# A change to a kernel

A Trainium2 kernel in Tile for eight cores. Each change is traced through the code before it is run; then its result is given, and at the end why.

## The inputs

From the reference program:

~~~python
kernel_name = 'mk_xattn_ffn_d1_seqx_r4_647808'
~~~

The reference program's inputs, by name, type and shape, before any split over the cores:

~~~text
x: bfloat16 [64, 128, 256]
ctx_1024: bfloat16 [64, 128, 256]
L0_xattn_igate_w: bfloat16 [8, 768]
L0_xattn_igate_b: bfloat16 [8]
L0_xattn_fgate_w: bfloat16 [8, 768]
L0_xattn_fgate_b: bfloat16 [8]
L0_xattn_ln_scale: bfloat16 [256]
L0_ffn_w1: bfloat16 [1024, 256]
L0_ffn_conv_w: bfloat16 [1024, 1, 3]
L0_ffn_conv_b: bfloat16 [1024]
L0_ffn_w2: bfloat16 [256, 1024]
~~~

## The kernel

This version passes the check below. Parts that the changes do not touch are left out, as marked.

~~~python
import math
import ml_dtypes
import numpy as np
from concourse import bass, mybir
from concourse.libnrt import PhysicalAddress
from concourse.replica_groups import get_dma_mask_from_physical, logical_to_physical_core_id
AX = ("core_a", "core_b", "hbm")
BF = mybir.dt.bfloat16
F32 = mybir.dt.float32
F16 = mybir.dt.float16
I16 = mybir.dt.int16
ALU = mybir.AluOpType
# ... lines 13 to 17 left out
FB = 2
NP = NB // FB
NH = 8
DH = 32
D = 256
HID = 1024
MAGIC = 1536.0
ARRIVE = dict(xa0=2.3, ca0=2.7, cst=3.3, wgr=4.0, xa1=4.6, ca1=5.0, gbr=5.7, w1s=7.6, xa2=9.7, ca2=10.5, lnb=10.7, cwb=13.2, cbb=13.7, w2s=15.2)
def input_shard_spec():
    return {"x": (AX, None, None), "ctx_1024": (AX, None, None)}
RANK = [
    (110, 157, 163, 78, 53, 106, 101, 63, 152, 80, 108),
    (111, 18, 71, 3, 8, 41),
    (142, 119, 160, 172, 7, 102),
    (40, 43, 144, 166, 156, 103),
# ... lines 33 to 39 stand in the diff
    (137, 50, 49, 54, 52, 65, 47, 96, 109, 1),
    (77, 37, 122, 55),
    (165, 88, 143, 183, 57, 117, 99, 2, 136, 154),
    (162, 20, 51, 81),
    (169, 175, 62, 91, 115, 161, 97, 74),
    (184, 72, 76, 151, 182, 68, 123),
    (28, 66, 146, 121, 23, 148, 126, 86),
    (168, 64, 107, 174, 155, 130, 33),
    (139, 69, 135, 27, 22, 83, 104, 75),
    (61, 127, 15, 147, 5, 35, 85),
    (30, 45, 60, 94, 112, 67, 100, 58),
    (178, 19, 177, 14, 21, 133),
    (48, 10, 132, 46, 150, 56, 176, 39),
# ... lines 53 to 63 stand in the diff
        self.cap[t.name] = (tag or name, bufs)
# ... lines 65 to 76 stand in the diff
        dims = [tuple(d) for d in ap.ap]
        row = dims[0][0] * size
        p0, off = divmod(ap.offset * size, row)
        idx = np.array([off], np.int64)
        for step, n in dims[1:]:
            if step:
                idx = (idx[:, None] + np.arange(n) * step * size).ravel()
        m = np.zeros(row // 2, bool)
        m[idx // 2] = True
# ... lines 86 to 95 stand in the diff
            allv = list(a) + list(k.values())
            writes = [v for v in ([k["out"]] if "out" in k else [a[0]]) if is_ap(v)]
            if method == "tensor_tensor_reduce":
                writes.append(a[7])
            if k.get("accum_out") is not None:
                writes.append(k["accum_out"])
            reads = [v for v in allv if is_ap(v) and not any(v is w for w in writes)]
            dur = self._cost(key, method, a, k, writes, reads)
            if key == "T":
                rows, parts = reads[0].ap[0][1], writes[0].ap[0][1]
# ... lines 106 to 111 stand in the diff
        op.dur = dur
        i = len(self.ops)
        for ap, wr in [(v, False) for v in list(reads) + list(after)] + [(v, True) for v in writes]:
            name = ap.tensor.name
            if name not in self.cap:
                continue
            op.tiles.add(name)
            psum = ap.space == bass.MemoryType.PSUM
            p0, p1, m = self._region(ap)
            op.avail = max(op.avail, self.arrive.get(ap.tensor.source_name, 0.0))
            log = self.acc.setdefault(name, [])
# ... lines 123 to 139 stand in the diff
            self.ops[j].users.append(i)
        return op
    @staticmethod
    def _cost(key, method, a, k, writes, reads):
        n_of = lambda ap: int(np.prod([d[1] for d in ap.ap[1:]] or [1]))
        ins = [r for r in reads if n_of(r) > 1 or len(reads) == 1]
        n = max([n_of(writes[0])] + [n_of(r) for r in ins])
        small = [r for r in reads if n_of(r) == 1 and n > 1]
        psum = any(r.space == bass.MemoryType.PSUM for r in reads)
        two = lambda ap: mybir.dt.size(ap.dtype) == 2
        if key == "T":
            cols = n_of(writes[0])
# ... lines 152 to 164 stand in the diff
            return 0.068 + 0.0063 * n
        acc = 1
        if method in ("tensor_copy", "tensor_scalar"):
            if psum:
                acc = 2 if two(reads[0]) else 1
            else:
                acc = 4 if two(reads[0]) and two(writes[0]) else 2
        elif method == "tensor_tensor" and not psum and all(two(v) for v in [writes[0]] + ins) and all(v.ap[-1][0] for v in ins):
            acc = 2
        return (66 + n / acc) / 960 + 0.06 * len(small)
    def run(self, start, gate=()):
        ops = self.ops
        for i, o in enumerate(ops):
# ... lines 178 to 184 stand in the diff
        for i in range(len(ops)):
            stack = [i]
            while stack:
                o = ops[stack[-1]]
                todo = [u for u in o.users if ops[u].path < 0.0]
                if todo:
                    stack.extend(todo)
                else:
                    o.path = o.dur + max([ops[u].path for u in o.users] or [0.0])
                    stack.pop()
        left = [len(o.deps) for o in ops]
        tile_left, live, freed = {}, {}, {}
        for o in ops:
            for t in o.tiles:
                tile_left[t] = tile_left.get(t, 0) + 1
        ends = {}
        held = {}
        free = dict(start)
        ready = {e: [] for e in free}
        for i, o in enumerate(ops):
            if not left[i]:
                ready[o.eng].append(i)
        order, ticks, mode, table = [], {}, None, "E"
        while len(order) < len(ops):
            best = None
            for e, lst in ready.items():
                cand = []
# ... lines 212 to 218 stand in the diff
                            tag, cap = self.cap[name]
                            pool = live.setdefault(tag, [0.0] * cap)
                            if not pool:
                                ok = False
                                break
                            t = max(t, min(pool))
                    if ok:
                        cand.append((t, o.prio, -o.path, i))
                if cand:
                    t_min = min(c[0] for c in cand)
                    c = min((c for c in cand if c[0] <= t_min + 0.06), key=lambda c: (c[1], c[2], c[3]))
                    urgent = [d for d in cand if d[1] < c[1] and d[0] < t_min + 0.35 * ops[c[3]].dur]
                    if urgent:
                        c = min(urgent)
                    if best is None or c[0] < best[0]:
                        best = c
            assert best is not None, "the schedule ran out of buffers: %s" % {t: [n for n in held if self.cap[n][0] == t] for t, p in live.items() if not p}
            t, _, _, i = best
            o = ops[i]
            if o.cols:
# ... lines 239 to 247 stand in the diff
            free[o.eng] = o.t1
            ready[o.eng].remove(i)
            order.append(i)
            for name in o.tiles:
# ... lines 252 to 256 left out
                ends[name] = max(ends.get(name, 0.0), o.t1 + 0.1)
                if not tile_left[name]:
                    live[tag].append(ends[name])
            for u in o.users:
                left[u] -= 1
                if not left[u]:
                    ready[ops[u].eng].append(u)
        for i in order:
            ops[i].emit()
def kernel(tc, ins, outs):
# ... lines 267 to 272 stand in the diff
    head = np.array([4 * (n % 2) + 2 * (n // 4) + (n // 2) % 2 for n in range(NH)])
    maskh = (r[:, None] % 8 == head[None, :]).astype(np.float32)
    negm = np.where(r[:, None] <= r[None, :], 0.0, -1e30)
    cls = (r // 8) % 4
    sel = np.stack([cls == 3, cls < 2, (cls == 2) * 1.0 - (cls == 3) * 1.0, cls == 1, (cls > 1) * -1.0, (cls == 0) * 1.0 - (cls == 1) * 1.0], 1)
    c_all = nc.inline_tensor(np.concatenate([
        np.concatenate([np.eye(128), maskh, negm], 1).astype(bf),
        np.concatenate([np.eye(128), sel], 1).astype(np.float32).view(bf),
        np.eye(128).astype(np.float16).view(bf)], 1))
    cpool = tc.tile_pool(name="const", bufs=1)
    wpool = tc.tile_pool(name="work", bufs=2)
    ppool = tc.tile_pool(name="psum", bufs=2, space=bass.MemoryType.PSUM)
    dpool = tc.tile_pool(name="dram", bufs=1, space=bass.MemoryType.DRAM)
    with cpool as cp, wpool as wp, ppool as pp, dpool as dp:
        def aux(shape, dt, name):
            return plan.tile(pp, shape, dt, name=name, tag="aux", bufs=2)
        cst = plan.tile(cp, [128, 660], BF, name="cst")
        idb, mskh, neg = cst[:, 0:128], cst[:, 128:136], cst[:, 136:264]
# ... lines 291 to 297 left out
        cx = [ca[0][:], ca[1][:], ca[2][:, 0:FB], ca[2][:, FB:2 * FB]]
        xr = x[:, :, :].rearrange("b p d -> p b d")
        cr = ctx[:, :, :].rearrange("b p d -> p b d")
        wgr = plan.tile(cp, [64, 768], BF, name="wgr")
# ... lines 302 to 305 left out
        lnb = plan.tile(cp, [128, D], BF, name="lnb")
        cwd = dp.tile([3, HID], BF, name="cwd")
        cwb = plan.tile(cp, [128, 3, HID], BF, name="cwb")
        ld = nc.sync.dma_start
        def load(i, lo, hi):
# ... lines 311 to 314 left out
        for i, nm in enumerate(("igate", "fgate")):
# ... lines 316 to 318 left out
        for i, nm in enumerate(("igate", "fgate")):
            src = ins[f"L0_xattn_{nm}_b"][:].rearrange("(o n u) -> o n u", o=1, u=1).to_broadcast([16, 8, 1])
            ld(out=gbr[:, i:i + 1], in_=src)
        ld(out=w1s[:], in_=ins["L0_ffn_w1"][:, :].rearrange("(m p) d -> p m d", p=128))
        ld(out=cwd[:], in_=ins["L0_ffn_conv_w"][:, :, :].rearrange("h o j -> (o j) h"))
        load(2, 2 * FB, 4 * FB)
        ld(out=lnb[:], in_=ins["L0_xattn_ln_scale"][:].rearrange("(o n) -> o n", o=1).to_broadcast([128, D]))
        ld(out=cwb[:].rearrange("p j h -> p (j h)"), in_=cwd[:].rearrange("j h -> (j h)").rearrange("(o n) -> o n", o=1).to_broadcast([128, 3 * HID]))
        ld(out=cbb[:], in_=ins["L0_ffn_conv_b"][:].rearrange("(m p) -> p m", p=128))
        ld(out=w2s[:], in_=ins["L0_ffn_w2"][:, :].rearrange("(m p) d -> p m d", p=128))
        nc.scalar.preload_act_table_set("natural_log_exp_and_others")
        ones = plan.tile(cp, [128, 128], BF, name="ones")
        G.memset(ones[:], 1.0)
        onesf = plan.tile(cp, [128, 128], F32, name="onesf")
        G.memset(onesf[:], 1.0)
        mhalf = plan.tile(cp, [128, 2], F32, name="mhalf")
        G.memset(mhalf[:], -0.5)
        lnc = plan.tile(cp, [128, 1], F32, name="lnc")
        G.memset(lnc[:], 0.5 * math.log(DH))
        epsc = plan.tile(cp, [128, 1], F32, name="epsc")
# ... lines 339 to 344 stand in the diff
            G.memset(t[:, :, :, DH + 1:DH + 2], -1.0)
        xqTs = [plan.tile(cp, [128, 2, FB, 130], BF, name=f"xqT{g}") for g in range(NP)]
        for t in xqTs:
            G.memset(t[:, :, :, 0:1], 0.0)
            G.memset(t[:, :, :, 129:130], 0.0)
        cbf = plan.tile(cp, [128, 8], F32, name="cbf")
        wg = plan.tile(cp, [128, 6, 64], BF, name="wg")
        gbf = plan.tile(cp, [128, 2], F32, name="gbf")
        def gate_weights():
# ... lines 354 to 360 stand in the diff
        def ln1(g):
            h = {}
            def ctxt():
                pt = plan.tile(pp, [128, FB, 2, 128], BF, name="pt", tag="mm", bufs=2)
# ... lines 365 to 371 stand in the diff
                for f in range(FB):
                    V.bn_stats(st[:, f], xs[g][:, f])
                for f in range(FB):
                    V.bn_aggr(mv[:, f], st[:, f])
                rs = plan.tile(wp, [128, FB], F32, name="rs1", bufs=2)
                if g < 2:
                    S.activation(rs[:], mv[:, :, 1], ACT.Ln, bias=epsc[:])
                    S.activation(rs[:], rs[:], ACT.Exp, scale=-0.5)
                else:
                    G.tensor_scalar(rs[:], mv[:, :, 1], 1e-5, 0.0, op0=ALU.add, op1=ALU.add)
                    G.tensor_tensor(rs[:], rs[:], mhalf[:], op=ALU.pow)
                h["mv"], h["rs"] = mv, rs
            def apply():
                q = plan.tile(wp, [128, FB, D], BF, name="q", bufs=2)
                for f in range(FB):
                    V.tensor_scalar(q[:, f], xs[g][:, f], h["mv"][:, f, 0:1], h["rs"][:, f:f + 1], op0=ALU.subtract, op1=ALU.mult)
                h["q"] = q
            def trans():
                q = h["q"]
                pt = plan.tile(pp, [128, FB, 2, 128], BF, name="pt", tag="mm", bufs=2)
# ... lines 392 to 400 stand in the diff
        def gates(g):
            h = {}
            def c0():
                if g == 0:
                    V.tensor_copy(gbf[:], gbr[:])
                pz = aux([128, 2, 128], F32, "pz")
                for ty in (1, 0):
                    for k in range(6):
                        for bb in range(GB):
                            T.matmul(pz[32 * bb:32 * bb + 32, ty], lhsT=wg[:, k, 32 * ty:32 * ty + 32], rhs=(qT if k < 2 else kT)[g * 2 + bb // FB][:, bb % FB, k % 2], start=(k == 0), stop=(k == 5))
                ab = plan.tile(wp, [128, 128], F32, name="ab", bufs=2)
                S.activation(ab[:], pz[:, 1], ACT.Abs, bias=gbf[:, 1:2])
                S.activation(ab[:], ab[:], ACT.Exp, scale=-1.0)
                S.activation(ab[:], ab[:], ACT.Ln, bias=1.0)
                z0 = plan.tile(wp, [128, 128], F32, name="z0", bufs=2)
                V.tensor_scalar(z0[:], pz[:, 1], gbf[:, 1:2], 0.0, op0=ALU.add, op1=ALU.min)
                h.update(pz=pz, ab=ab, z0=z0)
            def c0b():
                pz, ab, z0 = h["pz"], h["ab"], h["z0"]
                cs = plan.tile(wp, [128, 128], F32, name="cs", bufs=2)
                V.tensor_tensor_scan(cs[:], z0[:], ab[:], 0.0, op0=ALU.add, op1=ALU.subtract)
                a = plan.tile(wp, [128, 128], F32, name="a", bufs=2)
                V.scalar_tensor_tensor(a[:], pz[:, 0], gbf[:, 0:1], cs[:], op0=ALU.add, op1=ALU.subtract)
                h.update(cs=cs, a=a)
            def c1():
                cs, a = h["cs"], h["a"]
                Mt = plan.tile(wp, [128, 128], F32, name="Mt", bufs=2)
                V.tensor_tensor_scan(Mt[:], a[:], a[:], -3.0e38, op0=ALU.max, op1=ALU.max)
                at = plan.tile(wp, [128, 128], F32, name="at", bufs=2)
                S.activation(at[:], a[:], ACT.Identity, scale=alp2, bias=bet2)
# ... lines 431 to 455 stand in the diff
                    for pd in pds:
                        T.matmul(pd[:], lhsT=idb, rhs=neg.unsqueeze(1).to_broadcast([128, 4, 128]), start=True, stop=False, after=[h["Lb"][:], h["Rm"][hf][:]])
                    for f, pd in enumerate(pds):
                        p0 = 32 * (2 * u + f)
                        T.matmul(pd[:], lhsT=h["Lb"][p0:p0 + 32], rhs=h["Rm"][hf][p0:p0 + 32], start=False, stop=True)
                    for f, pd in enumerate(pds):
                        S.activation(Dm[g * 2 + u][:, hf, :, f], pd[:].rearrange("p (i s) -> p i s", i=2), ACT.Exp)
# ... lines 463 to 465 left out
        W1 = plan.tile(cp, [128, 2, 3, HID], BF, name="W1")
        W2 = plan.tile(cp, [128, 8, D], BF, name="W2")
        def wmean(nm, w, u):
            def run():
                if u == 0:
                    mw[nm] = plan.tile(cp, [128, 2], F32, name=f"sa{nm}")
                junk = plan.tile(wp, [128, 1024], BF, name="junk", bufs=1)
                S.activation(junk[:], w[:].rearrange("p m d -> p (m d)")[:, 1024 * u:1024 * u + 1024], ACT.Abs, accum_out=mw[nm][:, u:u + 1])
            return run
        def wscale(nm):
            def run():
                sa = mw[nm]
                ps = aux([128, 1], F32, "ps")
                for u in range(2):
                    T.matmul(ps[:], lhsT=onesf[:], rhs=sa[:, u:u + 1], start=(u == 0), stop=(u == 1))
                m_ = plan.tile(cp, [128, 1], F32, name=f"mw{nm}")
                V.tensor_scalar(m_[:], ps[:], 1.0 / (HID * D), 1e-5, op0=ALU.mult, op1=ALU.max)
                mr = plan.tile(cp, [128, 1], F32, name=f"mr{nm}")
                V.reciprocal(mr[:], m_[:])
                mw[nm] = (m_, mr)
            return run
        def wtern(nm, w):
            def run():
                wt = plan.tile(wp, [128, 2048], F16, name="wt", bufs=1)
                V.tensor_scalar(wt[:], w[:].rearrange("p m d -> p (m d)"), mw[nm][1][:], MAGIC, op0=ALU.mult, op1=ALU.add)
                V.tensor_scalar(wt[:], wt[:], MAGIC - 1.0, MAGIC + 1.0, op0=ALU.max, op1=ALU.min)
                wts[nm] = wt
            return run
        w1T = plan.tile(cp, [128, 2, HID], BF, name="w1T")
        def w1trans(k):
            def run():
                wt = wts["1"][:].rearrange("p (m d) -> p m d", m=8)
                pt = plan.tile(pp, [128, 8, 128], F16, name="ptw", tag="mm", bufs=2)
                for m in range(8):
                    T.transpose(pt[:, m], wt[:, m, k * 128:(k + 1) * 128], idh)
                S.activation(w1T[:, k], pt[:].rearrange("p m h -> p (m h)"), ACT.Identity, bias=mag[:])
# ... lines 502 to 509 stand in the diff
                wt = wts["2"][:].rearrange("p (m d) -> p m d", m=2)
                pt = plan.tile(pp, [128, 4, 2, 128], F16, name="ptv", tag="mm", bufs=2)
                for kk in range(4):
                    k = half * 4 + kk
                    for m in range(2):
                        T.transpose(pt[:, kk, m], wt[:, m, k * 128:(k + 1) * 128], idh)
                S.activation(W2[:, half * 4:(half + 1) * 4], pt[:].rearrange("p k m d -> p k (m d)"), ACT.Identity, bias=mag[:])
            return run
        ys = [plan.tile(cp, [128, FB, D], BF, name=f"ys{g}") for g in range(NP)]
        x2s, mxs = {}, {}
        def attn(g, fast=False):
            h = {}
            def qkm(hf):
# ... lines 523 to 545 left out
            def norm():
# ... lines 547 to 551 left out
                for sg in range(2):
                    for f in range(FB):
                        other = en[b // GB][:, b % GB + f] if sg == 0 else den[:, f, :, 0]
                        V.scalar_tensor_tensor(den[:, f, :, 0], h["pn", f][:, :, DH + sg], eps, other, op0=ALU.add, op1=ALU.max)
                for f in range(FB):
                    V.reciprocal(den[:, f], den[:, f])
                if fast:
                    for f in range(FB):
                        V.tensor_tensor(hS[:, f], h["pn", f][:, :, 0:DH], den[:, f].to_broadcast([128, NH, DH]), op=ALU.mult)
# ... lines 561 to 564 left out
                for f in range(FB):
                    V.tensor_tensor_reduce(hS[:, f], h["pn", f][:, :, 0:DH], den[:, f].to_broadcast([128, NH, DH]), 1.0, 0.0, ALU.mult, ALU.add, sh[:, 0, f:f + 1])
                    S.activation(junk[:], hS[:, f].rearrange("p h e -> p (h e)"), ACT.Square, accum_out=sh[:, 1, f:f + 1])
            def stat():
                h["r"], h["nmr"] = moments(h["sh"], True)
            def apply():
# ... lines 571 to 577 stand in the diff
                mx = plan.tile(wp, [128, 2, FB], F32, name="mx", bufs=2)
                junk = plan.tile(wp, [128, D], BF, name="junk2", bufs=2)
                for f in range(FB):
                    V.tensor_tensor_reduce(x2[:, f], h["t"][:, f], xs[g][:, f], 1.0, 0.0, ALU.add, ALU.add, mx[:, 0, f:f + 1])
                    S.activation(junk[:], x2[:, f], ACT.Square, accum_out=mx[:, 1, f:f + 1])
                x2s[g], mxs[g] = x2, mx
            def fstat():
                h["mv"], h["r"] = bn_moments([h["hS"][:, f].rearrange("p h e -> p (h e)") for f in range(FB)])
            def fapply():
                t = plan.tile(wp, [128, FB, D], F32, name="t1", bufs=2)
                for f in range(FB):
                    V.scalar_tensor_tensor(t[:, f], h["hS"][:, f].rearrange("p h e -> p (h e)"), h["mv"][:, f, 0:1], lnb[:], op0=ALU.subtract, op1=ALU.mult)
                h["t"] = t
            def fresid():
                x2 = plan.tile(wp, [128, FB, D], F32, name="x2", bufs=4)
                for f in range(FB):
                    V.scalar_tensor_tensor(x2[:, f], h["t"][:, f], h["r"][:, f:f + 1], xs[g][:, f], op0=ALU.mult, op1=ALU.add)
# ... lines 595 to 608 left out
        def moments(s, full):
            nm = plan.tile(wp, [128, FB], F32, name="nm_", bufs=2)
# ... lines 611 to 614 left out
            V.tensor_tensor(q[:], nm[:], nm[:], op=ALU.mult)
            V.tensor_tensor(v[:], v[:], q[:], op=ALU.subtract)
            rr = plan.tile(wp, [128, FB], F32, name="r_", bufs=2)
            G.tensor_tensor(rr[:], v[:], mhalf[:], op=ALU.pow)
            if full:
                V.tensor_tensor(nm[:], nm[:], rr[:], op=ALU.mult)
            return rr, nm
        def quant(g, fast=False):
            h = {}
            def c0():
                c = plan.tile(wp, [128, FB, D], F32, name="c", bufs=2)
                h["am"] = plan.tile(wp, [128, FB], F32, name="amx", bufs=2)
                if fast:
                    mv, h["r"] = bn_moments([x2s[g][:, f] for f in range(FB)])
                    for f in range(FB):
                        V.tensor_scalar(c[:, f], x2s[g][:, f], mv[:, f, 0:1], None, op0=ALU.subtract)
# ... lines 631 to 637 stand in the diff
                rr = h["r"]
                d = plan.tile(wp, [128, 3, FB], F32, name="d_", bufs=2)
                V.tensor_tensor(d[:, 0], h["am"][:], rr[:], op=ALU.mult)
                V.tensor_scalar(d[:, 0], d[:, 0], 1e-5, 1.0 / 127.0, op0=ALU.max, op1=ALU.mult)
                V.reciprocal(d[:, 1], d[:, 0])
                V.tensor_tensor(d[:, 1], d[:, 1], rr[:], op=ALU.mult)
                V.tensor_scalar(d[:, 2], d[:, 0], mw["1"][0][:], None, op0=ALU.mult)
                h["d"] = d
            def c2():
                d = h["d"]
# ... lines 648 to 662 stand in the diff
            lo, hi = fs[0], fs[-1] + 1
            n = (hi - lo) * 128
            def tile(m):
                def run():
                    if m == 0 and lo == 0:
                        hss[g] = plan.tile(wp, [128, 8, FB * 128], BF, name="hs", bufs=2)
                    ph = plan.tile(pp, [128, n], F32, name="ph", tag="mm", bufs=2)
                    i = 0
                    for j in range(3):
                        for k in range(2):
                            T.matmul(ph[:], lhsT=W1[:, k, j, m * 128:(m + 1) * 128], rhs=xqTs[g][:, k, lo:hi, j:j + 128], start=(i == 0), stop=(i == 5))
                            i += 1
                    S.activation(hss[g][:, m, lo * 128:hi * 128], ph[:], ACT.Silu, bias=cbf[:, m:m + 1])
                return run
            return [tile(m) for m in range(8)]
        def ffn2(g, fs=(0, 1)):
            h = {}
            lo, nf = fs[0], len(fs)
            n = nf * 128
            tail = nf == 1
# ... lines 683 to 692 left out
            def c1():
# ... lines 694 to 697 left out
                f3 = plan.tile(wp, [128, nf, 128], BF, name=f"f3{n}", bufs=2)
                V.tensor_tensor(f3[:].rearrange("p f t -> p (f t)"), f1[:, 0], f1[:, 1], op=ALU.max)
                pf = aux([128, nf, 128], BF, "pf")
                for f in range(nf):
                    T.transpose(pf[:, f], f3[:, f], idb)
                h["pf"] = pf
            def c2():
                am = plan.tile(wp, [128, nf], F32, name=f"am2{n}", bufs=2)
                V.tensor_reduce(am[:], h["pf"][:], axis=AXL.X, op=ALU.max)
                V.tensor_scalar(am[:], am[:], 1e-5, 1.0 / 127.0, op0=ALU.max, op1=ALU.mult)
# ... lines 708 to 721 stand in the diff
                hq = buf("hq", 8, BF, 2)
# ... lines 723 to 734 stand in the diff
                    py = aux([128, D], F32, "py")
                    for k in range(8):
                        kk = k if tail else (k + 4) % 8
                        T.matmul(py[:], lhsT=h["hq"][:, kk, f * 128:(f + 1) * 128], rhs=W2[:, kk], start=(k == 0), stop=(k == 7))
                    if tail:
                        V.scalar_tensor_tensor(ys[g][:, lo + f], py[:], h["iv"][:, f:f + 1], x2s[g][:, lo + f], op0=ALU.mult, op1=ALU.add)
                    else:
                        yt = plan.tile(wp, [128, D], F32, name="yt", bufs=2)
                        S.activation(yt[:], py[:], ACT.Copy, scale=h["iv"][:, f:f + 1])
                        G.tensor_tensor(ys[g][:, f], yt[:], x2s[g][:, f], op=ALU.add)
                    if f == nf - 1:
                        b0 = g * FB + lo
                        src = ys[g][:, lo:lo + nf]
                        plan.add("Y", "dma", (), {}, lambda: nc.sync.dma_start(out=out[b0:b0 + nf].rearrange("b p d -> p b d"), in_=src), dur=0.1, reads=[src])
                return run
            return [c0, c1, c2, c3] + [mm2(f) for f in range(nf)]
        pieces = [(0, 0, 2), (1, 0, 2), (2, 0, 2), (3, 0, 1), (3, 1, 2)]
        every = [plan.tile(cp, [128, 8, hi - lo, D], BF, name=f"every{g}{lo}") for g, lo, hi in pieces]
        with tc.collective(replica_groups=[list(range(8))], shared_outs=[e[:] for e in every], sems=len(pieces)) as cc:
            def gather(i):
                def run():
                    g, lo, hi = pieces[i]
                    plan.add("G", "send", (), {}, emit(i), dur=0.5, reads=[ys[g][:, lo:hi]])
                return run
            def emit(i):
                def run():
                    g, lo, hi = pieces[i]
                    for arm in tc.SwitchCoreId([ET.Pool, ET.SP], n=128):
                        rank = arm.logical % 8
                        root = logical_to_physical_core_id(arm.logical - rank, arm.node_id_4)
                        if rank == 0:
# ... lines 766 to 769 left out
                            for b in range(lo, hi):
                                dst = out[:, :, :].rearrange("(s b) p d -> b p s d", b=NB)[g * FB + b]
                                nc.sync.dma_start(out=dst[:, 1:8], in_=every[i][:, 1:8, b - lo])
                        else:
                            pa = PhysicalAddress.from_phys(root, node_id=arm.node_id_4)
                            mask = get_dma_mask_from_physical(arm.pa.phys, root)
# ... lines 776 to 782 stand in the diff
            go(L[0] + [gate_weights] + L[1])
            go(G0[:6])
            go([wmean("1", w1s, 0), wmean("1", w1s, 1), wscale("1"), wtern("1", w1s), w1trans(0), w1trans(1)])
            go([w1fold(k, j) for j in range(3) for k in range(2)])
# ... lines 787 to 793 stand in the diff
            for g in range(1, NP):
# ... lines 795 to 804 stand in the diff
~~~

## The check

Each version is built for the chip and then run in the instruction-level simulator with its race detector on. The run must end, and the outputs must be finite and agree with the reference within bounds. A version can fail by a data race, a semaphore race, a deadlock, NaN or inf, wrong values, a read of memory that it has not written, or a refusal by the build. The simulator fills memory that was never written with NaN and refuses most reads of bytes that still belong to an earlier tile. Tile gives a tile its slot at its first write; tiles of one tag take their slots in the order in which the code first writes them, while other ready work may be reordered; a deadlock over slots is found when the kernel is built. The race detector takes semaphore waits and drains, with what follows from them, as order. Queue order serves between TensorE's matmuls and transposes, except in the row-tile case below; on another engine it does not order a compute instruction's write after an earlier compute instruction's read, whatever the distance. It also counts as data races, when nothing orders them, two engines on one PSUM bank and 32-partition quadrant, reads included; two matmuls from different row tiles of one tiling mode into one bank and quadrant; and two Pool instructions in which different Q7 cores both read or both write the same 16 partitions, the cores being counted from each operand's start partition. A wait on an engine's compute instruction covers its earlier compute instructions. Most reads of SBUF or PSUM bytes last written under another tensor's name are refused, padding included.

## Change 1, to the kernel above

~~~diff
--- before.py
+++ after.py
@@ -33,7 +33,8 @@
     (113, 158, 44, 13, 0, 32, 42, 92, 145, 4),
     (120, 17, 29, 118),
     (149, 95),
-    (180, 181, 89, 11, 73, 167, 140, 171, 114, 153, 128, 31, 26, 125, 159, 105, 129, 90),
+    (180, 181, 89, 11, 73, 167, 140, 171, 114, 153, 128, 31, 26),
+    (125, 159, 105, 129, 90),
     (170, 134, 34, 141, 116, 179),
     (9, 131, 85, 70, 16, 84, 36, 6, 124, 25),
     (164, 38, 12, 59),
@@ -53,11 +54,13 @@
     (98, 82, 79, 24, 138, 87),
 ]
 RANK_FIRST, RANK_COPY = 173, 93
+PICK = ""
 WINDOW, PHASE, TABLE = 3.413, 1.87, 1.3
 class _Op:
-    __slots__ = ("eng", "emit", "dur", "lat", "table", "prio", "deps", "users", "tiles", "t0", "t1", "path", "avail", "cols", "mode", "phase")
+    __slots__ = ("eng", "emit", "dur", "lat", "table", "prio", "deps", "users", "tiles", "t0", "t1", "path", "avail", "cols", "mode", "phase", "load", "alts", "ham")
 class _Plan:
     def __init__(self, nc, arrive):
+        self.objs, self.picks = {}, iter(PICK)
         self.nc, self.arrive, self.ops, self.acc, self.cap, self.prio, self.phase = nc, arrive, [], {}, {}, RANK_FIRST, 0
     def tile(self, pool, shape, dt, name, tag=None, bufs=1):
         t = pool.tile(shape, dt, name=name, tag=tag or name, bufs=bufs)
@@ -65,12 +68,33 @@
         return t
     def engine(self, key, obj):
         plan = self
+        self.objs[key] = obj
         class Proxy:
             def __getattr__(self, method):
                 def call(*a, after=(), **k):
                     plan.add(key, method, a, k, lambda: getattr(obj, method)(*a, **k), after=after)
                 return call
         return Proxy()
+    def flex(self, keys):
+        plan = self
+        class Proxy:
+            def __getattr__(self, method):
+                def call(*a, **k):
+                    key = keys[int(next(plan.picks, "0"))]
+                    forms = {e: plan._form(e, method, a, k) for e in keys}
+                    m, b, d = forms[key]
+                    plan.add(key, m, b, d, lambda: getattr(plan.objs[key], m)(*b, **d), alts=forms, keys=keys)
+                return call
+        return Proxy()
+    def _form(self, key, method, a, k):
+        if key != "A":
+            return method, a, k
+        if method == "tensor_copy":
+            return "copy", a, k
+        if k.get("op0") == ALU.mult and k.get("op1") == ALU.add:
+            return "activation", (a[0], a[1], ACT.Identity), dict(scale=a[2], bias=a[3])
+        assert k.get("op0") == ALU.add and a[3] is None
+        return "activation", (a[0], a[1], ACT.Identity), dict(bias=a[2])
     @staticmethod
     def _region(ap):
         size = mybir.dt.size(ap.dtype)
@@ -86,10 +110,10 @@
         if size == 4:
             m[idx // 2 + 1] = True
         return p0, p0 + dims[0][1], m
-    def add(self, key, method, a, k, emit, dur=None, reads=(), writes=(), after=()):
+    def add(self, key, method, a, k, emit, dur=None, reads=(), writes=(), after=(), alts=None, keys=None):
         op = _Op()
         op.cols = op.mode = None
-        op.phase = self.phase
+        op.phase, op.load, op.alts = self.phase, 0.0, None
         op.eng, op.emit, op.prio, op.deps, op.users, op.tiles, op.table, op.avail = key, emit, self.prio, {}, [], set(), None, 0.0
         if dur is None:
             is_ap = lambda v: isinstance(v, bass.AP)
@@ -106,6 +130,14 @@
                 share = 0.5 if rows == 32 else 0.25 if parts == 32 else 1.0
                 op.cols = int(np.prod([d[1] for d in writes[0].ap[1:]])) * share * (4 if mybir.dt.size(reads[0].dtype) == 4 else 1)
                 op.mode = (rows, parts)
+                op.ham = op.cols * rows / 128 * (2 if rows == 32 else 1)
+                op.load = max(int(np.prod([d[1] for d in r.ap[1:]])) for r in reads if r is k.get("lhsT") or "lhsT" not in k) * share * (4 if mybir.dt.size(reads[0].dtype) == 4 else 1)
+            if alts:
+                op.alts = {}
+                for e, (m, b, d) in alts.items():
+                    v = list(b) + list(d.values())
+                    op.alts[e] = self._cost(e, m, b, d, writes, [x for x in v if is_ap(x) and not any(x is w for w in writes)])
+                op.alts = [(e, op.alts[e]) for e in keys]
             if key == "A":
                 f = [v for v in allv if isinstance(v, mybir.ActivationFunctionType)]
                 op.table = {"Exp": "E", "Ln": "E", "Silu": "S"}.get(f[0].name) if f else None
@@ -123,17 +155,25 @@
             for j, w, q0, q1, n in log:
                 if j != i and (wr or w) and q0 < p1 and p0 < q1:
                     o = self.ops[j]
-                    if o.eng == key == "T" and wr and w:
-                        lat = 0.0
-                    elif psum and o.eng != key:
-                        lat = 0.2
-                    elif (m & n).any():
-                        lat = 0.0 if key == "T" == o.eng else (0.13 if o.eng == key else 0.2)
-                    else:
+                    over = (m & n).any()
+                    lats = []
+                    for same in (True, False):
+                        if same and key == "T" and wr and w:
+                            lat = 0.0
+                        elif psum and not same:
+                            lat = 0.2
+                        elif over:
+                            lat = 0.2 if not same else 0.0 if key == "T" else 0.13
+                        else:
+                            lat = None
+                        if not w and lat is not None:
+                            lat = 0.0 if same else 0.1
+                        lats.append(lat)
+                    fixed = not (op.alts or o.alts)
+                    if fixed and lats[o.eng != key] is None or lats == [None, None]:
                         continue
-                    if not w:
-                        lat = 0.0 if o.eng == key else 0.1
-                    op.deps[j] = max(op.deps.get(j, 0.0), lat)
+                    old = op.deps.get(j, (0.0, 0.0))
+                    op.deps[j] = tuple(max(x, y or 0.0) for x, y in zip(old, lats))
             log.append((i, wr, p0, p1, m))
         self.ops.append(op)
         for j in op.deps:
@@ -152,13 +192,16 @@
             f32 = mybir.dt.size(reads[0].dtype) == 4
             return max(0.026, cols * 0.00056 * (4 if f32 else 1))
         if key == "A":
-            return (n * 0.833 + (51 if psum else 93) + 93 * len(small) + 93 * (k.get("accum_out") is not None)) / 1000
+            return (n * 0.833 + (51 if psum else 93) + 93 * len(small)) / 1000 + 0.093 * (k.get("accum_out") is not None)
         if key == "G":
             if any(getattr(v, "name", "") == "pow" for v in list(a) + list(k.values())):
                 return 0.17 + 0.165 * n * 1.5
             if method == "tensor_tensor":
-                return 0.1 + 0.00203 * n
-            return (0.18 if small or n < 64 else 0.1) + 0.001 * n
+                return 0.08 + 0.00195 * n + 0.05 * (not two(ins[0]))
+            if method == "tensor_copy":
+                return 0.1 + 0.00088 * n
+            op0 = getattr(k.get("op0"), "name", "")
+            return 0.18 + n * (0.0039 if op0 == "subtract" else 0.0028 if len(small) == 1 and op0 == "add" and k.get("op1") is None else 0.0012)
         if method == "tensor_tensor_scan":
             return 0.07 + 0.0019 * n
         if method == "reciprocal":
@@ -178,7 +221,7 @@
             if o.table:
                 for j, n in enumerate(ops):
                     if n.table and n.phase < o.phase and j not in o.deps:
-                        o.deps[j] = 0.0
+                        o.deps[j] = (0.0, 0.0)
                         n.users.append(i)
         for o in ops:
             o.path = -1.0
@@ -212,7 +255,7 @@
                 for i in lst:
                     o = ops[i]
                     swap = TABLE if o.table and o.table != table else 0.0
-                    t = max([free[e] + swap, o.avail] + [ops[j].t1 + l for j, l in o.deps.items()])
+                    t = max([free[e] + swap, o.avail] + [ops[j].t1 + l[ops[j].eng != e] for j, l in o.deps.items()])
                     ok = True
                     for name in o.tiles:
                         if name not in held:
@@ -239,9 +282,9 @@
                 k = int((t + PHASE) // WINDOW)
                 hot = ticks.get(k - 1, 0.0) >= 3060
                 fill = 0.0 if t < free["T"] + 0.02 else 0.055 if hot else 0.107
-                o.dur = max(0.026, o.cols * (0.000513 if hot else 0.000835)) + fill + (0.107 if o.mode != mode else 0.0)
+                o.dur = max(0.026, max(o.cols, o.load) * (0.000513 if hot else 0.000835)) + fill + (0.107 if o.mode != mode else 0.0)
                 mode = o.mode
-                ticks[k] = ticks.get(k, 0.0) + o.cols
+                ticks[k] = ticks.get(k, 0.0) + o.ham
             if o.table:
                 table = o.table
             o.t0, o.t1 = t, t + o.dur
@@ -267,6 +310,7 @@
     nc = tc.nc
     plan = _Plan(nc, ARRIVE)
     V, S, G, T = (plan.engine(k, e) for k, e in (("V", nc.vector), ("A", nc.scalar), ("G", nc.gpsimd), ("T", nc.tensor)))
+    VG, AV, GV, GAV, VGA, AVG = (plan.flex(k) for k in ("VG", "AV", "GV", "GAV", "VGA", "AVG"))
     x, ctx, out = ins["x"], ins["ctx_1024"], outs[0]
     bf = ml_dtypes.bfloat16
     r = np.arange(128)
@@ -339,6 +383,8 @@
         G.memset(epsc[:], 1e-5)
         mag = plan.tile(cp, [128, 1], F32, name="mag")
         G.memset(mag[:], -MAGIC)
+        magp = plan.tile(cp, [128, 1], F32, name="magp")
+        G.memset(magp[:], MAGIC)
         vaug = [plan.tile(cp, [128, FB, NH, DH + 2], BF, name=f"vaug{g}") for g in range(NP)]
         for t in vaug:
             G.memset(t[:, :, :, DH:DH + 1], 1.0)
@@ -354,7 +400,7 @@
             pw = aux([128, 6, 64], BF, "pw")
             for k in range(6):
                 T.transpose(pw[:, k], wgr[:, k * 128:(k + 1) * 128], idb[0:64, 0:64])
-            S.copy(wg[:], pw[:])
+            AV.tensor_copy(wg[:], pw[:])
         qT = [plan.tile(cp, [128, FB, 2, 128], BF, name=f"qT{g}") for g in range(NP)]
         kT = [plan.tile(cp, [128, FB, 2, 128], BF, name=f"kT{g}") for g in range(NP)]
         lnq = {}
@@ -365,7 +411,7 @@
                 for f in range(FB):
                     for k in range(2):
                         T.transpose(pt[:, f, k], cx[g][:, f, k * 128:(k + 1) * 128], idb)
-                S.copy(kT[g][:], pt[:])
+                AV.tensor_copy(kT[g][:], pt[:])
             def stats():
                 mv = plan.tile(wp, [128, FB, 2], F32, name="mv1", bufs=2)
                 st = plan.tile(wp, [128, FB, 6], F32, name="st1", bufs=2)
@@ -392,9 +438,9 @@
                 for f in range(FB):
                     for k in range(2):
                         T.transpose(pt[:, f, k], q[:, f, k * 128:(k + 1) * 128], idb)
-                S.copy(qT[g][:], pt[:])
+                AV.tensor_copy(qT[g][:], pt[:])
             def va():
-                G.tensor_copy(vaug[g][:, :, :, 0:DH], cx[g].rearrange("p f (h e) -> p f h e", h=NH))
+                GAV.tensor_copy(vaug[g][:, :, :, 0:DH], cx[g].rearrange("p f (h e) -> p f h e", h=NH))
             return [ctxt, stats, apply, trans, va]
         Dm = [plan.tile(cp, [128, 2, 2, FB, 256], BF, name=f"Dm{g}") for g in range(NP)]
         en = [plan.tile(cp, [128, GB, NH], F32, name=f"en{g}") for g in range(2)]
@@ -431,25 +477,25 @@
                 mt = plan.tile(wp, [128, 128], F32, name="mt", bufs=2)
                 S.activation(mt[:], Mt[:], ACT.Identity, scale=alp, bias=bet)
                 Mh = plan.tile(wp, [128, 128], BF, name="Mh", bufs=2)
-                V.tensor_copy(Mh[:], Mt[:])
+                VGA.tensor_copy(Mh[:], Mt[:])
                 ah = plan.tile(wp, [128, 128], BF, name="ah", bufs=2)
-                V.tensor_copy(ah[:], a[:])
+                VGA.tensor_copy(ah[:], a[:])
                 Rb = plan.tile(wp, [128, 1, 128], BF, name="Rb", bufs=2)
                 V.scalar_tensor_tensor(Rb[:, 0], Mh[:], gam, mt[:], op0=ALU.mult, op1=ALU.add)
                 Rms = []
                 for hf in range(2):
                     Rm = plan.tile(wp, [128, NH // 2, 128], BF, name=f"Rm{hf}", bufs=2)
-                    V.tensor_tensor(Rm[:], Rb[:].to_broadcast([128, 4, 128]), mskh[:, 4 * hf:4 * hf + 4].unsqueeze(2).to_broadcast([128, 4, 128]), op=ALU.mult)
+                    VG.tensor_tensor(Rm[:], Rb[:].to_broadcast([128, 4, 128]), mskh[:, 4 * hf:4 * hf + 4].unsqueeze(2).to_broadcast([128, 4, 128]), op=ALU.mult)
                     Rms.append(Rm)
                 Lb = plan.tile(wp, [128, 128], BF, name="Lb", bufs=2)
                 V.scalar_tensor_tensor(Lb[:], ah[:], gam2, at[:], op0=ALU.mult, op1=ALU.add)
-                V.tensor_tensor(cs[:], cs[:], Mt[:], op=ALU.add)
+                VG.tensor_tensor(cs[:], cs[:], Mt[:], op=ALU.add)
                 h.update(Rm=Rms, Lb=Lb)
             def c3():
                 pm = aux([128, GB, NH], F32, "pm")
                 T.matmul(pm[:], lhsT=h["cs"][:], rhs=idf.rearrange("p (b c h) -> p b c h", b=GB, c=4)[:, :, 0], start=True, stop=True)
                 S.activation(en[g][:], pm[:], ACT.Exp, scale=-1.0, bias=lnc[:])
-                G.tensor_scalar(en[g][:], en[g][:], 1e-6 * math.sqrt(DH), 0.0, op0=ALU.add, op1=ALU.add)
+                GV.tensor_scalar(en[g][:], en[g][:], 1e-6 * math.sqrt(DH), 0.0, op0=ALU.add, op1=ALU.add)
             def dm(u, hf):
                 def run():
                     pds = [plan.tile(pp, [128, 512], F32, name="pd", tag="mm", bufs=2) for _ in range(FB)]
@@ -502,8 +548,7 @@
             return run
         def w1fold(k, j):
             def run():
-                eng = G if j == 2 else V
-                eng.tensor_tensor(W1[:, k, j], w1T[:, k], cwb[:, j], op=ALU.mult)
+                (GV if j == 2 else VG).tensor_tensor(W1[:, k, j], w1T[:, k], cwb[:, j], op=ALU.mult)
             return run
         def w2trans(half):
             def run():
@@ -571,7 +616,7 @@
                 t = plan.tile(wp, [128, FB, D], F32, name="t1", bufs=2)
                 for f in range(FB):
                     S.activation(t[:, f], h["hS"][:, f].rearrange("p h e -> p (h e)"), ACT.Identity, scale=h["r"][:, f:f + 1], bias=h["nmr"][:, f:f + 1])
-                    G.tensor_tensor(t[:, f], t[:, f], lnb[:], op=ALU.mult)
+                    GV.tensor_tensor(t[:, f], t[:, f], lnb[:], op=ALU.mult)
                 h["t"] = t
             def resid():
                 x2 = plan.tile(wp, [128, FB, D], F32, name="x2", bufs=4)
@@ -631,7 +676,7 @@
                 else:
                     h["r"], nm = moments(mxs[g], False)
                     for f in range(FB):
-                        S.activation(c[:, f], x2s[g][:, f], ACT.Identity, bias=nm[:, f:f + 1])
+                        AVG.tensor_scalar(c[:, f], x2s[g][:, f], nm[:, f:f + 1], None, op0=ALU.add)
                 V.tensor_reduce(h["am"][:], c[:], axis=AXL.X, op=ALU.max, apply_absolute_value=True)
                 h["c"] = c
             def c1():
@@ -648,15 +693,15 @@
                 ch = plan.tile(wp, [128, FB, D], F16, name="ch", bufs=2)
                 xq = plan.tile(wp, [128, FB, D], BF, name="xq", bufs=2)
                 for f in range(FB):
-                    V.tensor_scalar(ch[:, f], h["c"][:, f], d[:, 1, f:f + 1], MAGIC, op0=ALU.mult, op1=ALU.add)
-                    (V if fast else G).tensor_scalar(xq[:, f], ch[:, f], -MAGIC, d[:, 2, f:f + 1], op0=ALU.add, op1=ALU.mult)
+                    VGA.tensor_scalar(ch[:, f], h["c"][:, f], d[:, 1, f:f + 1], magp[:], op0=ALU.mult, op1=ALU.add)
+                    (VG if fast else GV).tensor_scalar(xq[:, f], ch[:, f], -MAGIC, d[:, 2, f:f + 1], op0=ALU.add, op1=ALU.mult)
                 h["xq"] = xq
             def c3():
                 pt = aux([128, 2, FB, 128], BF, "ptq")
                 for f in range(FB):
                     for k in range(2):
                         T.transpose(pt[:, k, f], h["xq"][:, f, k * 128:(k + 1) * 128], idb)
-                S.copy(xqTs[g][:, :, :, 1:129], pt[:])
+                AV.tensor_copy(xqTs[g][:, :, :, 1:129], pt[:])
             return [c0, c1, c2, c3]
         hss, bufd = {}, {}
         def ffn1(g, fs=(0, 1)):
@@ -708,14 +753,14 @@
                 sb = plan.tile(wp, [128, nf, 1], BF, name=f"sb{n}", bufs=2)
                 V.reciprocal(sb[:, :, 0], am[:])
                 dg = plan.tile(wp, [128, nf, 128], BF, name=f"dg{n}", bufs=2)
-                (V if tail else G).tensor_tensor(dg[:], idb.unsqueeze(1).to_broadcast([128, nf, 128]), sb[:].to_broadcast([128, nf, 128]), op=ALU.mult)
+                (VG if tail else GV).tensor_tensor(dg[:], idb.unsqueeze(1).to_broadcast([128, nf, 128]), sb[:].to_broadcast([128, nf, 128]), op=ALU.mult)
                 iv = plan.tile(wp, [128, nf], F32, name=f"iv{n}", bufs=2)
                 V.reciprocal(iv[:], sb[:, :, 0])
                 V.tensor_scalar(iv[:], iv[:], mw["2"][0][:], None, op0=ALU.mult)
                 pb = aux([128, n], F32, "pb")
                 T.matmul(pb[:], lhsT=ones[:], rhs=dg[:].rearrange("p f t -> p (f t)"), start=True, stop=True)
                 sbc = plan.tile(wp, [128, 1, n], BF, name=f"sbc{n}", bufs=2)
-                S.copy(sbc[:, 0], pb[:])
+                AV.tensor_copy(sbc[:, 0], pb[:])
                 h.update(iv=iv, sbc=sbc)
             def c3():
                 hi = buf("hi", 8, I16, 1)
@@ -723,12 +768,7 @@
                 for u in range(2):
                     sl = slice(4 * u, 4 * u + 4)
                     V.tensor_tensor(hi[:, sl], hss[g][:, sl, lo * 128:lo * 128 + n], h["sbc"][:].to_broadcast([128, 4, n]), op=ALU.mult)
-                    if tail:
-                        V.tensor_copy(hq[:, sl], hi[:, sl])
-                    elif u == 0:
-                        G.tensor_copy(hq[:, sl], hi[:, sl])
-                    else:
-                        S.copy(hq[:, sl], hi[:, sl])
+                    (VGA if tail else (GAV, AVG)[u]).tensor_copy(hq[:, sl], hi[:, sl])
                 h["hq"] = hq
             def mm2(f):
                 def run():
@@ -776,7 +816,8 @@
                             cc.remote_dma(every[i][:, rank], ys[g][:, lo:hi], remote_sem=cc.sems[i], pid=pa.pnc, routing_id=pa.rid, dma_engine_mask=mask)
                 return run
             rank = iter(RANK)
-            def go(chunks):
+            def go(chunks, phase=0):
+                plan.phase = phase
                 for c, plan.prio in zip(chunks, next(rank), strict=True):
                     c()
             L, G0, G1 = [ln1(g) for g in range(NP)], gates(0), gates(1)
@@ -787,7 +828,8 @@
             go(attn(0, True))
             go(quant(0, True))
             go(G0[6:])
-            go(L[2] + L[3] + G1)
+            go(L[2] + L[3] + G1[:3])
+            go(G1[3:], 2)
             go([wmean("2", w2s, 0), wmean("2", w2s, 1), wscale("2"), wtern("2", w2s), w2trans(0), w2trans(1)])
             plan.prio = RANK_COPY
             V.tensor_copy(cbf[:], cbb[:])
@@ -795,10 +837,10 @@
                 go(attn(g))
                 go(quant(g))
             for g in range(NP - 1):
-                go(ffn1(g))
+                go(ffn1(g), 3 if g else 1)
                 go(ffn2(g) + [gather(g)])
             for f in range(2):
-                go(ffn1(3, (f,)))
+                go(ffn1(3, (f,)), 3)
                 go(ffn2(3, (f,)) + [gather(3 + f)])
             with tc.manual_schedule(), nc.allow_low_precision(reason="bf16 quantisation scale, the same one dequantises"):
                 plan.run({"V": 0.0, "A": 1.6, "G": 0.5, "T": 0.0, "Y": 0.0})
~~~

### Trace

**Step 1. Hunks in order.**
- RANK: the 18-entry tuple becomes 13 and 5.
- `PICK = ""`, new `_Op` slots `load`, `alts`, `ham`; `_Plan` gains `objs` and `picks`.
- `engine` records `objs[key]`; new `flex` and `_form`.
- `add`: new `alts`/`keys`, T-op `ham` and `load`, alternative costs.
- Dependency latencies become pairs (same engine, other engine).
- `_cost`: the ACT formula rewritten with the same value, new Pool formulas. `run`: pairs indexed by `ops[j].eng != e`; T duration and tick formulas altered.
- Six flex proxies; a const tile `magp` [128,1] F32.
- Copies, tensor_scalars and tensor_tensors move to proxies; `ch` takes `magp[:]` in place of the immediate `MAGIC`.
- `go` takes a phase: G1[3:] is 2, ffn1(0) is 1, ffn1(1..3) is 3, the rest 0.

**Step 2. Which engine each proxy yields.** `key = keys[int(next(plan.picks, "0"))]` with an empty iterator gives index 0 always. So AV gives A, VG and VGA give V, GV and GAV give G, AVG gives A. Against the removed lines: `S.copy(wg...)`, `kT`, `qT`, `xqTs` and `sbc` stay on A; `va` stays on G; `Mh`, `ah`, `Rm`, `cs` stay on V; `en` stays on G; w1fold gives G for j=2 and V otherwise; `dg` is V in the tail and G otherwise; `hq` is V in the tail, G for u=0 and A for u=1. No instruction changes engine, so no Pool instruction gains a PSUM operand.

**Step 3. Are the emitted forms the same?** `_form("A", "tensor_copy")` gives `copy` with the same arguments. For the quant centring, `op0=ALU.add` and `a[3] is None` pass the assert and yield `activation(c, x2, Identity, bias=nm)`, which is the removed instruction. VGA.tensor_scalar has op0 mult and op1 add, so its A form is built without reaching the assert; it is only costed. AV and GAV see tensor_copy only, so no form can raise. The emit lambda closes over `key, m, b, d`, local to each `call`, so there is no late binding across calls.

**Step 4. `magp`.** The writer is `G.memset(magp[:], MAGIC)`, recorded in the plan before any reader, on all 128 partitions. The reader is `V.tensor_scalar(ch, c, d[:, 1, f:f+1], magp[:])`. The Trainium skill says two [P,1] scalars in one Vector instruction must share a dtype: `d_` and `magp` are both F32. All start at partition 0, so quadrants agree. The value 1536.0 is the same, rounding into F16 as before. It is a read through a named tile, so Tile supplies the wait. The added space is one padded slot of 32 bytes per partition.

**Step 5. The planner's Python.** `is_ap` and `reads` exist in the `dur is None` branch, where `alts` is handled. The `load` generator is never empty: a matmul has `lhsT` among `reads`, and a transpose has no `lhsT` key, so all reads count. `two(ins[0])` on Pool is reached for tensor_tensor after the pow branch; every such call has an input with more than one element. `ham` is set wherever `cols` is. The dma and send calls pass `dur` and `reads`, so they skip this. `deps` entries are pairs at all three printed writers and at the reader `l[ops[j].eng != e]`. The phase writer was changed to `(0.0, 0.0)` too.

**Step 6. Does a dropped dependency lose order?** For fixed ops, None at the actual engine index skips, as the old `else: continue` did. A flexible op adds more edges. These order the plan only; the waits of the emitted instructions come from Tile, so latency changes cannot remove a semaphore.

**Step 7. RANK lengths under `strict=True`.** L[2]+L[3] is 5+5, and G1[:3] adds 3, giving 13: the first tuple has 13. The old total of 18 means gates returns 8, so G1[3:] has 5: the second tuple has 5. Later tuples keep their places: six for the w2 list, then 10 and 4 for attn and quant. No mismatch arises.

**Step 8. Do phases form a dependency cycle?** Table ops are Exp, Ln and Silu on A. Phase 1 Silus of ffn1(0) wait for all phase 0 table ops, among them those of L[0], L[1], G0, and G1's first three chunks; none of those reads xqT0 or hs. Phase 2, the G1 `dm` Exps and whichever others are in G1[3:], waits for ffn1(0); ffn1(0) needs W1 and xqTs[0], and xqTs[0] comes from Dm[0], en[0] and attn(0). Dm[2] and Dm[3] feed attn(2) and attn(3) only. Would those later phase 0 chunks hold a table op? The printed ones use Square, Identity and pow on Pool; `moments` shows pow; ffn2 shows Copy. Parts of attn, `bn_moments` and ffn2 are left out. On the printed lines no cycle exists.

**Step 9. Can the phases starve slots?** Tag `mm` has two slots, shared by `pt`, `pd`, `ph`, `ptw` and `ptv`. The T matmuls of `dm` carry no table, so phases do not hold them. If both `pd` of a G1 dm took the slots before ffn1(0) finished, their Exps would wait on Silus whose `ph` has no slot, and "the schedule ran out of buffers" would fire. Likewise two `ph` of ffn1(0) taken before L[3]'s transposes would block G1's c0. The order is decided by readiness and prio. ctx reaches the core at 10.5 while cwb arrives at 13.2, and the folds, then ffn1, come after, which favours L[2] and L[3] going first. For dm against ffn1(0), prios 125..90 against 169..74 do not settle it; G1's dm needs c0, c0b and c1 after L[3], and ffn1(0) needs all of quant(0). The phases place G1's Exps after ffn1(0). The greedy result cannot be formed by hand; this stays a real risk, not a shown failure.

**Step 10. Aux slots.** `pm` may be held in one of two aux slots until its Exp if c3 lies in phase 2; ffn1(0) itself uses no aux, and one slot is left to quant and the gates.

**Step 11. Weighing.** With PICK empty, the emitted instructions are the old ones save the pointer scalar, in a new order that Tile synchronises. Riskiest new access: `magp[:]`, closed by its memset and shared F32 dtype. The only open fault is the `mm` starvation of step 9, which would be a build-time deadlock; no printed line forces it. The forecast is a pass, with deadlock as the alternative.

Verdict before the run: it passes the check (chance of passing: 64 in 100).

### Result

The version was refused by the build.

~~~text
AssertionError: the schedule ran out of buffers: {'xa2': ['xa2_109'], 'cbf': ['cbf_154'], 'ones': ['ones_139'], 'mhalf': ['mhalf_141'], 'lnc': ['lnc_142'], 'magp': ['magp_145'], 'vaug2': ['vaug2_148'], 'vaug3': ['vaug3_149'], 'xqT0': ['xqT0_150'], 'xqT1': ['xqT1_151'], 'xqT2': ['xqT2_152'], 'xqT3': ['xqT3_153'], 'mm': ['pt_186', 'pt_191', 'pt_193', 'pt_198', 'pt_258', 'pt_252', 'pd_213', 'pd_214', 'pd_215', 'pd_216', 'ptw_225', 'pt_257', 'pd_250', 'pd_251', 'ptw_226', 'pt_263', 'pd_248', 'pd_249', 'ptv_294', 'ptv_295', 'pd_278', 'pd_285'], 'cst': ['cst_106'], 'qk': ['pq_229', 'pq_227', 'pq_296', 'pq_298', 'pq_325', 'pq_323'], 'kT3': ['kT3_164'], 'mw1': ['mw1_222'], 'W1': ['W1_171'], 'lnb': ['lnb_118'], 'mw2': ['mw2_291'], 'qT3': ['qT3_160'], 'W2': ['W2_172']}
~~~

## Trying a fix

Step 9 found this: `mm` ends in `pd_278` and `pd_285`, both G1's, and lists no `ph`. Their Exps await ffn1(0)'s Silus. A repair must gate the matmuls that take slots in every nonzero phase; phase 3's `ph` could starve G1's `pd` likewise.

~~~diff
--- before.py
+++ after.py
@@ -219,5 +219,5 @@
         ops = self.ops
         for i, o in enumerate(ops):
-            if o.table:
+            if o.table or o.phase and o.eng == "T":
                 for j, n in enumerate(ops):
                     if n.table and n.phase < o.phase and j not in o.deps:
~~~

A `pd`, `pm` or `ph` of a later phase now takes its slot only after the earlier phases' table operations, so it cannot starve them. Its results leave only through operations already gated, so no new cycle arises. No memory is added. What remains is another slot shortage in `qk` or `aux` through left-out parts, or an ordering fault in the simulator that the build refusal hid. Both look less likely than a pass. Chance of passing: 80 in 100.

The patched version passed the check.

The run confirms that gating the later phases' matmuls lets the planner finish and the check pass; the patched version was not run on a chip. No run tested the phase 1 or phase 3 gate alone. The patch cures the fault and keeps the phases. It gives up overlap of those matmuls, the `aux` user `pm` likely among them, with earlier table operations. The "must" of the try is too strict: the slot test in `run`, `if not pool:`, is another place to mend. The message lists 22 `mm` names for two slots, so most of them had already given their slot back; that the last two still held theirs is read from the order of the list.

## Why change 1 failed

The deciding rule is the kernel's own: `n.phase < o.phase` orders only operations that carry a table, while a slot is taken by the first operation that touches its tile, here a matmul without a table. So an edge between two Exps or Silus does not order the slots that their matmuls take. Before the change `self.phase` began at 0 and no printed line altered it, so the phase loop added no edge.

On a chip. The build refuses this version, so no program exists and nothing reaches a chip.

The trace in hindsight. Step 9 described this cycle and quoted the assertion, then left it as "a real risk, not a shown failure". It used the arrival of `ctx` at 10.5 and `cwb` at 13.2 only to put L[2] and L[3] ahead of `ffn1`. The same gap favours G1's `dm` matmuls: they need `Lb` and `Rm`, whereas even the first `ph` matmul needs a `W1` fold, hence `cwb`, as well as all of `quant(0)`. Nothing in the phase rule held those matmuls back, and one early `pd` in each slot is enough, even from two different `dm` chunks. That made the deadlock the likelier result.

Step 8 looked for a cycle through phase edges and data only; the edge that closes it is slot ownership. Step 5 speaks of "all three printed writers" of dependency pairs, but the print shows two: the `tuple(...)` line and the `(0.0, 0.0)` line. Step 7's counts of 13 and 5 hold.

To carry over. When a planner gains ordering edges between consumers of one small tile tag, check whether producers of the later group can take all its slots while the earlier group still needs one. Here two `mm` slots and an unordered matmul ahead of an ordered Exp were enough.
